# A change to a kernel

A Trainium2 kernel in raw Bass. Each change is traced through the code before it is run; then its result is given, and at the end why.

## The kernel

This version passes the check below. Parts that the changes do not touch are left out, as marked.

~~~python
from contextlib import ExitStack
import numpy as np
import concourse.bass as bass
from concourse import mybir
F32 = mybir.dt.float32
F32R = mybir.dt.float32r
I32 = mybir.dt.int32
U32 = mybir.dt.uint32
ALU = mybir.AluOpType
ACT = mybir.ActivationFunctionType
AX_X = mybir.AxisListType.X
P = 128
# ... lines 13 to 18 left out
def build(nc, x, adj, Wl, bl, Ws, bs, Wr, br, ln_w, ln_b,
          enc_w, enc_b, sw_w, sw_b, w1, b1, w2, b2, out):
    B, S, D = x.shape
    L = Wl.shape[0]
    C = D // P
    E, _, R = w1.shape
# ... lines 25 to 32 left out
    BATCH = 4
# ... lines 34 to 38 left out
    with ctx:
        def sb(name, shape, dt=F32, where=ctx):
            return where.enter_context(nc.sbuf_tensor(name, shape, dt))
        def sem(name):
            return ctx.enter_context(nc.semaphore(name))
# ... lines 44 to 46 left out
        bank = [ctx.enter_context(nc.psum_tensor(f"bank{k}", [P, 512], F32)) for k in range(8)]
# ... lines 48 to 62 left out
        route_done, route_w_made, route_made = sem("route_done"), sem("route_w_made"), sem("route_made")
        w2_cleared, w2_high_made, w2_spare_made, w2_low_made = map(sem, (
# ... lines 65 to 67 left out
        ids_made, pads_cleared, row_consts = sem("ids_made"), sem("pads_cleared"), sem("row_consts")
        ends_done, ends_ready, tiles_ready = sem("ends_done"), sem("ends_ready"), sem("tiles_ready")
        gnn_ctx = ExitStack()
        with gnn_ctx:
# ... lines 72 to 103 left out
            bn = ring_sb(2, "bn", [P, 6])
            mv = ring_sb(2, "mv", [P, 2])
# ... lines 106 to 112 stand in the diff
            enc_in = sb("enc_in", [P, C, R], F32, gnn_ctx)
            encT = sb("encT", [R, C, P], F32, gnn_ctx)
# ... lines 115 to 121 left out
            earlier = sb("earlier", [P, P], F32, gnn_ctx)
            minus_half = sb("minus_half", [P, 1], F32, gnn_ctx)
            route_w = sb("route_w", [P, C, E], F32, gnn_ctx)
# ... lines 125 to 145 left out
            x_loaded = [sem(f"x_loaded{k}") for k in range(2)]
            xres_loaded = sem("xres_loaded")
# ... lines 148 to 154 stand in the diff
            carried, first_added, second_added, third_added, counts_ready = map(sem, (
                "carried", "first_added", "second_added", "third_added", "counts_ready"))
            places_done, placed_done, dest_done, ids_done, ids_moved, dest_ready = map(sem, (
                "places_done", "placed_done", "dest_done", "ids_done", "ids_moved", "dest_ready"))
# ... lines 159 to 163 left out
            hT_done, hT_ready, hThi_ready, hTlo_ready = map(sem, ("hT_done", "hT_ready", "hThi_ready", "hTlo_ready"))
            scores_done, max_done, negmax_ready, exp_done = map(sem, ("scores_done", "max_done", "negmax_ready", "exp_done"))
            delta_ready, own_ready, deltaT_done, deltaThi_ready, deltaTlo_ready = map(sem, (
                "delta_ready", "own_ready", "deltaT_done", "deltaThi_ready", "deltaTlo_ready"))
            uphi_ready, downhi_ready, uplo_ready, downlo_ready = map(sem, (
                "uphi_ready", "downhi_ready", "uplo_ready", "downlo_ready"))
            denom_done, denomsq_done = map(sem, ("denom_done", "denomsq_done"))
            opened = sem("opened")
            selfseed_ready, leftseed_ready, rightseed_ready = map(sem, ("selfseed_ready", "leftseed_ready", "rightseed_ready"))
            self_done, left_done, right_done, ctx_done = map(sem, ("self_done", "left_done", "right_done", "ctx_done"))
            selfterm_ready, lefthi_ready, leftlo_ready, righthi_ready, rightlo_ready = map(sem, (
                "selfterm_ready", "lefthi_ready", "leftlo_ready", "righthi_ready", "rightlo_ready"))
            bn_done, stats_done, eps_added, scale_ready, centred, tail_done, relu_done = map(sem, (
                "bn_done", "stats_done", "eps_added", "scale_ready", "centred", "tail_done", "relu_done"))
            x1_ready = sem("x1_ready")
            hT_bank, turned_bank, score_bank = bank[0], bank[1], bank[7]
            left_bank, right_bank, self_bank = bank[2], bank[3], bank[4]
            ctx_banks = (bank[5], bank[6])
# ... lines 182 to 188 stand in the diff
            weight_banks = (bank[4], bank[5], bank[6])
            LAG = 2
            UNITS = L * B
# ... lines 192 to 194 left out
            TURN_LAG, LOGIT_LAG, CHOICE_LAG, PLACE_LAG, SCATTER_LAG = LAG + 2, LAG + 3, LAG + 4, LAG + 5, LAG + 6
            def place(s, l):
                if l == 0:
                    return s if isinstance(s, int) and s < LAG else s * 2 - LAG
                return s + B if isinstance(s, int) and s + LAG >= B else s * 2 + (LAG + 1)
            def known(s, l, key):
                return None if isinstance(s, int) and not 0 <= s < B else (s, l, key)
# ... lines 202 to 207 left out
            def second(i, key, half):
                if isinstance(i, int) and i < LAG:
# ... lines 210 to 214 left out
            def slots(i, key):
                for half in range(2):
                    u, w, v = around(i, key, half)
                    if u or (isinstance(i, int) and i == B + LAG and half == 0):
# ... lines 219 to 221 left out
            def number(u, half):
                n = place(u[0], u[1])
                return n, n % 2 if isinstance(n, int) else half
            def later(n):
                return not isinstance(n, int) or n > 0
# ... lines 227 to 236 left out
            def batch_end(i, key, lag):
                s = sample(i, key, lag)
                return s if s and s[1] % BATCH == BATCH - 1 else None
# ... lines 240 to 249 left out
            def after(s, batches):
                return not isinstance(s, int) or s >= batches * BATCH
# ... lines 252 to 260 left out
            with nc.Block() as block:
# ... lines 262 to 323 left out
                def _(pe):
                    def turn_h(v, n):
# ... lines 326 to 330 left out
                        if later(n):
                            pe.wait_ge(hThi_ready, n)
                        rows = h0 if l == 0 else h1[key % 2]
                        for c in range(C):
                            last = pe.transpose(hT_bank[:, c * P:(c + 1) * P], rows[:, c * P:(c + 1) * P], ident[:])
                        last.then_inc(hT_done, 1)
                    def scores(n):
# ... lines 338 to 340 left out
                        for c in range(C):
                            hc = hT[:, c * P:(c + 1) * P]
                            last = pe.matmul(score_bank[:, SCORES], hc, hc, start=(c == 0), stop=(c == C - 1))
                        last.then_inc(scores_done, 1)
                    def project(o, l, m, k):
                        for c in range(C):
                            hi, lo = hT_hi[k][:, c * P:(c + 1) * P], hT_lo[k][:, c * P:(c + 1) * P]
                            w_hi, w_lo = wT_hi[:, l, m, c, :], wT_lo[:, l, m, c, :]
                            pe.matmul(o, hi, w_hi, start=False, stop=False, skip_group_check=True)
                            pe.matmul(o, hi, w_lo, start=False, stop=False, skip_group_check=True)
                            last = pe.matmul(o, lo, w_hi, start=False, stop=(c == C - 1), skip_group_check=True)
                        return last
                    def project_self(u, n, k):
                        pe.wait_ge(hThi_ready, n + 1)
# ... lines 355 to 363 left out
                    def turn_delta(n):
                        pe.wait_ge(delta_ready, n + 1)
                        if isinstance(n, int) and n == 1:
                            pe.wait_ge(route_made, 1)
                        if later(n):
                            pe.wait_ge(deltaTlo_ready, n)
                        pe.transpose(turned_bank[:, TURNED], delta[:], ident[:]).then_inc(deltaT_done, 1)
                    def aggregate(n, k):
# ... lines 372 to 377 left out
                        pe.matmul(o, up_hi, left_hi[:], start=False, stop=False, skip_group_check=True)
                        pe.matmul(o, up_hi, left_lo[:], start=False, stop=False, skip_group_check=True)
                        pe.wait_ge(rightlo_ready, n + 1)
                        pe.wait_ge(downhi_ready, n + 1)
                        pe.matmul(o, down_hi, right_hi[:], start=False, stop=False, skip_group_check=True)
                        pe.matmul(o, down_hi, right_lo[:], start=False, stop=False, skip_group_check=True)
                        pe.wait_ge(uplo_ready, n + 1)
                        pe.matmul(o, up_lo, left_hi[:], start=False, stop=False, skip_group_check=True)
                        pe.wait_ge(downlo_ready, n + 1)
                        pe.matmul(o, down_lo, right_hi[:], start=False, stop=True, skip_group_check=True
                                  ).then_inc(ctx_done, 1)
                    def turn_x1_first(s, k, n):
# ... lines 390 to 418 stand in the diff
                        pe.wait_ge(one_hot_ready, s + 1)
                        if after(s, 1):
                            pe.wait_ge(placed_done, s + 1 - BATCH)
# ... lines 422 to 425 left out
                    def make_router():
                        pe.wait_ge(const_in, 16 * CONST_LOADS)
                        for c in range(C):
                            last = pe.transpose(setup_bank[0:R, c * P:(c + 1) * P], enc_in[:, c, :], ident[:])
                        last.then_inc(encT_done, 1)
# ... lines 431 to 436 left out
                    def turn_weights(l):
                        pe.wait_ge(wt_in[l], 16 * 3)
                        for m in range(3):
                            for dc in range(C):
# ... lines 441 to 443 left out
                                for oc in range(C):
                                    last = pe.transpose(weight_banks[n % 3][:, oc * P:(oc + 1) * P],
                                                        stage[:, m, l, oc, dc * P:(dc + 1) * P], ident[:])
                                last.then_inc(wT_done, 1)
                    def open_banks():
# ... lines 449 to 451 left out
                        for b in (left_bank, right_bank, self_bank, *ctx_banks):
                            last = pe.matmul(b[:, 0:D], ident_r[:], wT_hi[:, 0, 0, 0, :], start=True, stop=True)
                        last.then_inc(opened, 1)
                    def step(i, key):
                        for half, u, _, v, t in slots(i, key):
# ... lines 457 to 460 left out
                                project_right(u, n, odd)
# ... lines 462 to 473 stand in the diff
                                turn_h(t, n + 2)
                            if turning:
                                turn_x1_last(*turning, n + 2 if t else UNITS)
# ... lines 477 to 481 left out
                            if u and isinstance(i, int) and i == 0:
# ... lines 483 to 494 left out
                    pe.wait_ge(placed_done, B)
# ... lines 496 to 498 left out
                def _(act):
                    def exponentials(n, odd):
                        act.wait_ge(negmax_ready, n + 1)
                        act.activation(score_bank[:, EXPO], score_bank[:, SCORES], ACT.Exp, bias=neg_max[odd][:, 0:1],
                                       scale=float(D) ** -0.5, accum_out=exp_sum[odd][:, 0:1]).then_inc(exp_done, 1)
                    def seed_left(u, n):
                        if later(n):
                            act.wait_ge(leftlo_ready, n)
                            act.wait_ge(lefthi_ready, n)
                        act.copy(left_bank[:, 0:D], bias_rep[0][:, u[1], :]).then_inc(leftseed_ready, 1)
                    def seed_right(u, n):
                        if later(n):
                            act.wait_ge(rightlo_ready, n)
                            act.wait_ge(righthi_ready, n)
                        act.copy(right_bank[:, 0:D], bias_rep[2][:, u[1], :]).then_inc(rightseed_ready, 1)
                    def seed_self(u, n):
                        if later(n):
                            act.wait_ge(selfterm_ready, n)
                        act.copy(self_bank[:, 0:D], bias_rep[1][:, u[1], :]).then_inc(selfseed_ready, 1)
                    def self_term(n, odd):
                        act.wait_ge(self_done, n + 1)
                        act.wait_ge(own_ready, n + 1)
                        if not isinstance(n, int) or n > 1:
# ... lines 522 to 524 left out
                    def normalise_x(s, k):
                        act.wait_ge(ln1_scale_ready, s + 1)
                        if later(s):
# ... lines 528 to 530 left out
                    def high_left(n):
                        act.wait_ge(left_done, n + 1)
                        if later(n):
                            act.wait_ge(ctx_done, n)
                        act.copy(left_hi[:], left_bank[:, 0:D]).then_inc(lefthi_ready, 1)
                    def high_right(n):
                        act.wait_ge(right_done, n + 1)
                        act.copy(right_hi[:], right_bank[:, 0:D]).then_inc(righthi_ready, 1)
                    def high_deltaT(n):
                        act.wait_ge(deltaT_done, n + 1)
# ... lines 541 to 566 stand in the diff
                            act.wait_ge(odds_sum_done, s + 1 - BATCH)
                        act.activation(odds[:].rearrange("p t e -> p (t e)"), below[:].rearrange("p t e -> p (t e)"),
                                       ACT.Exp, scale=-1.0).then_inc(odds_ready, BATCH)
                    def split_w2(e, copy):
                        if copy == 0:
# ... lines 572 to 574 left out
                            act.copy(w2_spare_top[e % 2][R:P, :], w2_top[R:P, e, :].bitcast(F32)).then_inc(w2_spare_made, 1)
                        elif copy == 1:
                            act.copy(w2_spare_bottom[e % 2][R:P, :], w2_bottom[R:P, e, :].bitcast(F32)
                                     ).then_inc(w2_spare_made, 1)
                        elif copy == 2:
                            act.copy(w2_top[0:R, e, :], w2_top[0:R, e, :].bitcast(F32))
                        else:
                            act.wait_ge(w2_spare_made, 2 * (e + 1))
                            act.copy(w2_bottom[0:LOW, e, :], w2_bottom[0:LOW, e, :].bitcast(F32)).then_inc(w2_high_made, 1)
                    def high_weights(l):
                        for m in range(3):
                            for dc in range(C):
                                n = (l * 3 + m) * C + dc
                                act.wait_ge(wT_done, n + 1)
                                act.copy(wT_hi[:, l, m, dc, :], weight_banks[n % 3][:, 0:D]).then_inc(wT_hi_made, 1)
                    def step(i, key):
                        for half, u, _, v, t in slots(i, key):
                            n = passed(i)
                            finished = half == 1 and sample(i, key, LAG + 1)
                            turned_over = half == 0 and sample(i, key, LOGIT_LAG)
                            compared = half == 0 and batch_end(i, key, CHOICE_LAG)
                            if u:
                                n, odd = number(u, half)
                                exponentials(n, odd)
                                seed_left(u, n)
                                seed_right(u, n)
# ... lines 601 to 607 stand in the diff
                                seed_self(v, n + 1)
                            if w2_turn(i, half):
# ... lines 610 to 613 left out
                                relu(finished[0])
                            if u:
# ... lines 616 to 622 stand in the diff
                    act.dma_start(sw_in[:], sw_w).then_inc(const_in, 16)
# ... lines 624 to 635 stand in the diff
                @block.vector
                def _(dve):
                    def x_stats(s, k):
                        dve.wait_ge(x_loaded[k], 8 * (s - k) + 16)
                        if later(s):
                            dve.wait_ge(ln1_stats_done, s)
                        dve.bn_stats(ln1_bn[:], x_in[k][:]).then_inc(ln1_bn_done, 1)
                    def x_moments(s):
                        dve.wait_ge(ln1_bn_done, s + 1)
                        if later(s):
                            dve.wait_ge(ln1_scale_ready, s)
                        dve.nop(nofuse=True)
                        dve.bn_aggr(ln1_mv[:], ln1_bn[:]).then_inc(ln1_stats_done, 1)
                    def row_maximum(n, odd):
                        dve.wait_ge(scores_done, n + 1)
                        dve.tensor_reduce(row_max[odd][:], score_bank[:, SCORES], AX_X, ALU.max).then_inc(max_done, 1)
# ... lines 652 to 654 left out
                    def masked_sums(u, n, odd):
# ... lines 656 to 658 left out
                        if later(n):
                            dve.wait_ge(deltaT_done, n)
                        if not isinstance(n, int) or n > 1:
                            dve.wait_ge(denom_done, n - 1)
                            dve.wait_ge(selfterm_ready, n - 1)
                        dve.tensor_tensor_reduce(delta[:], score_bank[:, EXPO], adj_in[key % ADJS][:], 1.0, 0.0,
# ... lines 665 to 668 left out
                    def denominator(n, odd):
                        dve.wait_ge(delta_ready, n + 1)
                        if not isinstance(n, int) or n > 1:
# ... lines 672 to 682 left out
                    def centre(w, n, odd):
                        dve.wait_ge(stats_done, n + 1)
                        o = ctx_banks[odd][:, 0:D]
                        dve.scalar_tensor_tensor(o, o, mv[odd][:, 0:1], gamma[:, w[1], :],
                                                 ALU.subtract, ALU.mult).then_inc(centred, 1)
                    def scale_shift(w, n, odd):
# ... lines 689 to 695 left out
                        else:
                            if later(s):
# ... lines 698 to 701 left out
                    def low_left(n):
                        dve.wait_ge(lefthi_ready, n + 1)
                        dve.tensor_tensor(left_lo[:], left_bank[:, 0:D], left_hi[:].bitcast(F32), ALU.subtract
                                          ).then_inc(leftlo_ready, 1)
                    def low_right(n):
                        dve.wait_ge(righthi_ready, n + 1)
                        dve.tensor_tensor(right_lo[:], right_bank[:, 0:D], right_hi[:].bitcast(F32), ALU.subtract
                                          ).then_inc(rightlo_ready, 1)
                    def low_deltaT(n):
                        dve.wait_ge(deltaThi_ready, n + 1)
                        if later(n):
                            dve.wait_ge(downlo_ready, n)
                        dve.tensor_tensor(turned_lo[:], turned_bank[:, TURNED], turned_hi[:].bitcast(F32),
                                          ALU.subtract).then_inc(deltaTlo_ready, 1)
                    def residual(s, k):
                        dve.wait_ge(relu_done, s + 1)
                        dve.wait_ge(xres_loaded, 16 * (s + 1))
                        if not isinstance(s, int) or s >= RING:
                            dve.wait_ge(scattered[k], 16 // RING * (s - k))
                        dve.tensor_tensor(rows[:, k, 0:D], tail_out[:], x_res[:], ALU.add).then_inc(x1_ready, 1)
                    def low_weights(l):
                        for m in range(3):
                            for dc in range(C):
                                n = (l * 3 + m) * C + dc
                                dve.wait_ge(wT_hi_made, n + 1)
                                dve.tensor_tensor(wT_lo[:, l, m, dc, :], weight_banks[n % 3][:, 0:D],
                                                  wT_hi[:, l, m, dc, :].bitcast(F32),
                                                  ALU.subtract).then_inc(wT_lo_made, 1)
                    def x1_stats(s, k):
                        dve.wait_ge(x1_ready, s + 1)
                        if later(s):
                            dve.wait_ge(x1_stats_done, s)
                        dve.bn_stats(x1_bn[:], rows[:, k, 0:D]).then_inc(x1_bn_done, 1)
                        dve.wait_ge(x1_bn_done, s + 1)
                        if later(s):
# ... lines 737 to 745 stand in the diff
                        dve.tensor_tensor(neg_logits[:], logits_of.rearrange("p (t e) -> p t e", e=E),
                                          rows[:, first:first + BATCH, SCALE].unsqueeze(2).broadcast_to([P, BATCH, E]),
                                          ALU.mult).then_inc(logits_read, BATCH)
                        dve.wait_ge(logits_read, s + 1)
                        dve.tensor_tensor(neg_logits[:], neg_logits[:],
                                          route_nb[:].unsqueeze(1).broadcast_to([P, BATCH, E]), ALU.add
                                          ).then_inc(neg_ready, BATCH)
                    def compare_logits(s):
                        dve.wait_ge(neg_ready, s + 1)
                        dve.tensor_reduce(lowest[:], neg_logits[:], AX_X, ALU.min).then_inc(lowest_done, BATCH)
                        dve.wait_ge(lowest_done, s + 1)
                        if after(s, 1):
                            dve.wait_ge(odds_ready, s + 1 - BATCH)
                            dve.wait_ge(key_done, s + 1 - BATCH)
                        dve.tensor_tensor(below[:], neg_logits[:], lowest[:].unsqueeze(2).broadcast_to([P, BATCH, E]),
                                          ALU.subtract).then_inc(below_ready, BATCH)
                    def weigh(s, k):
# ... lines 763 to 766 left out
                        if after(s, 1):
# ... lines 768 to 773 left out
                    def choose(s):
# ... lines 775 to 777 left out
                        if after(s, 1):
# ... lines 779 to 782 left out
                    def read_places(s):
                        dve.wait_ge(places_done, s + 1)
                        if after(s, 1):
                            dve.wait_ge(dest_done, s + 1 - BATCH)
                        dve.tensor_tensor(placed[:], places_of.rearrange("p (t e) -> p t e", e=E), one_hot[:], ALU.mult
                                          ).then_inc(placed_done, BATCH)
# ... lines 789 to 796 left out
                    def destinations(s, k):
                        first = k - (BATCH - 1)
                        dve.wait_ge(ids_done, s + 1)
                        dve.wait_ge(placed_done, s + 1)
# ... lines 801 to 805 left out
                    def low_w2(e, part):
                        dve.wait_ge(w2_high_made, e + 1)
                        if part == 0:
                            dve.tensor_tensor(w2_top[R:P, e, :], w2_top[R:P, e, :].bitcast(F32),
                                              w2_spare_top[e % 2][R:P, :].bitcast(F32), ALU.subtract
                                              ).then_inc(w2_low_made, 1)
                        else:
                            dve.tensor_tensor(w2_bottom[LOW:P, e, :], w2_bottom[LOW:P, e, :].bitcast(F32),
                                              w2_spare_bottom[e % 2][LOW:P, :].bitcast(F32), ALU.subtract
                                              ).then_inc(w2_low_made, 1)
                    def tile_table():
# ... lines 817 to 820 left out
                        dve.tensor_tensor(o["held"][:], ends_of[0:1, :], o["bases"][:], ALU.subtract).then_inc(table, 1)
# ... lines 822 to 850 left out
                        dve.wait_ge(table, 12)
                        dve.tensor_scalar(tile_row[:], o["row"][:], float(TAIL), None, ALU.min).then_inc(tiles_ready, 1)
# ... lines 853 to 858 stand in the diff
                        dve.wait_ge(ident_made, 1)
                        dve.tensor_copy(ident_r[:], ident[:]).then_inc(ident_r_made, 1)
                    def centre_encoder():
# ... lines 862 to 867 left out
                        dve.tensor_scalar(encT[:], turned_enc.rearrange("r (c p) -> r c p", c=C), enc_mean[:, 0:1], None,
                                          ALU.subtract).then_inc(encT_made, 1)
                    def router():
                        dve.wait_ge(route_done, 1)
                        by_chunk = route_parts[:, 0:C * E].rearrange("p (c e) -> p c e", c=C)
                        dve.tensor_scalar(route_w[:], by_chunk, -1.0, None, ALU.mult).then_inc(route_w_made, 1)
# ... lines 874 to 887 stand in the diff
                            counted = half == 1 and batch_end(i, key, PLACE_LAG)
                            if half == 0 and isinstance(i, int) and i < LAG:
                                x_stats(i + 2, key % 2)
                                x_moments(i + 2)
# ... lines 892 to 897 stand in the diff
                                denominator(n, odd)
                            if w:
# ... lines 900 to 903 left out
                            if half == 0 and known(i + 2, 0, key + 2) and not (isinstance(i, int) and i < LAG):
# ... lines 905 to 910 left out
                            if w2_turn_before(i, half):
# ... lines 912 to 930 stand in the diff
                                choose(chosen[0])
# ... lines 932 to 943 left out
                    def first_steps(i, key):
                        step(i, key)
                        if isinstance(i, int) and i == 0:
# ... lines 947 to 955 left out
                def _(pool):
                    def split_hT(n, odd):
                        pool.wait_ge(hThi_ready, n + 1)
                        if not isinstance(n, int) or n > 1:
                            pool.wait_ge(right_done, n - 1)
                        pool.tensor_tensor(hT_lo[odd][:], hT[:], hT_hi[odd][:].bitcast(F32), ALU.subtract
                                           ).then_inc(hTlo_ready, 1)
                    def x1_scale(s, k):
                        pool.wait_ge(x1_stats_done, s + 1)
                        if later(s):
                            pool.wait_ge(x1_rstd_done, s)
                        pool.nop(nofuse=True)
# ... lines 968 to 1004 left out
                    def cut_high(n):
                        pool.wait_ge(deltaThi_ready, n + 1)
# ... lines 1007 to 1009 left out
                        pool.affine_select(out=deltaT_hi[:, 0:P], in_=turned_hi[:], compare_op=ALU.is_gt, fill=0.0,
                                           base=0, pattern=[[-1, P]], channel_multiplier=1).then_inc(uphi_ready, 1)
                        pool.affine_select(out=deltaT_hi[:, P:2 * P], in_=turned_hi[:], compare_op=ALU.is_gt, fill=0.0,
                                           base=0, pattern=[[1, P]], channel_multiplier=-1).then_inc(downhi_ready, 1)
                    def cut_low(n):
                        pool.wait_ge(deltaTlo_ready, n + 1)
                        pool.nop(nofuse=True)
                        pool.affine_select(out=deltaT_lo[:, 0:P], in_=turned_lo[:], compare_op=ALU.is_gt, fill=0.0,
                                           base=0, pattern=[[-1, P]], channel_multiplier=1).then_inc(uplo_ready, 1)
                        pool.affine_select(out=deltaT_lo[:, P:2 * P], in_=turned_lo[:], compare_op=ALU.is_gt, fill=0.0,
                                           base=0, pattern=[[1, P]], channel_multiplier=-1).then_inc(downlo_ready, 1)
# ... lines 1021 to 1037 left out
                    def x_scale(s):
# ... lines 1039 to 1048 left out
                        pool.nop(nofuse=True)
                        pool.tensor_scalar(ln1_shift[:], ln1_mv[:, 0:1], ln1_scale[:, 0:1], -1.0,
                                           ALU.mult, ALU.mult).then_inc(ln1_scale_ready, 1)
                    def step(i, key):
                        for half, u, w, _, t in slots(i, key):
                            if half == 0 and isinstance(i, int) and i < LAG:
# ... lines 1055 to 1061 left out
                            chosen = half == 0 and batch_end(i, key, PLACE_LAG)
# ... lines 1063 to 1069 left out
                            if half == 0 and known(i + 2, 0, key + 2) and not (isinstance(i, int) and i < LAG):
# ... lines 1071 to 1078 left out
                    pool.nop(nofuse=True)
                    pool.affine_select(out=ident[:], in_=ident[:], compare_op=ALU.not_equal, fill=1.0,
                                       base=0, pattern=[[-1, P]], channel_multiplier=1).then_inc(ident_made, 1)
                    x_scale(0)
                    split_hT(0, 0)
                    x_scale(1)
# ... lines 1085 to 1090 stand in the diff
                    pool.iota(ids[:], pattern=[[P, BATCH]], base=0, channel_multiplier=1,
                              allow_small_or_imprecise_dtypes=True).then_inc(ids_made, 1)
                    pool.wait_ge(pads_cleared, 1)
                    pool.iota(pads[:].bitcast(I32)[:, :, ID], pattern=[[1, T]], base=TOKENS, channel_multiplier=T
                              ).then_inc(pads_made, 1)
                    for name, pattern in (("starts", [[0, E], [TILE, TILES_OF]]), ("numbers", [[1, TILES], [0, E]]),
                                          ("bases", [[CAP, E]]), ("lower", [[1, E], [-1, E]])):
                        pool.iota(one_row[name][:], pattern=pattern, base=0, channel_multiplier=0,
                                  allow_small_or_imprecise_dtypes=True).then_inc(row_consts, 1)
                    pool.wait_ge(row_consts, 4)
                    pool.nop(nofuse=True)
# ... lines 1102 to 1105 left out
        with ffn_ctx:
# ... lines 1107 to 1121 left out
            n2_act_ready, n2_dve_ready, turned, first_copied, last_copied = map(sem, (
                "n2_act_ready", "n2_dve_ready", "turned", "first_copied", "last_copied"))
            w1_picked, b1_picked, hidden_done, gelu_ready, gelu_top_ready, gelu_bottom_ready = map(sem, (
# ... lines 1125 to 1142 left out
            with nc.Block() as block:
# ... lines 1144 to 1164 left out
                def _(pe):
                    def turn(j, k):
# ... lines 1167 to 1172 left out
                        for c in range(C):
                            o = first[:, c * TILE:(c + 1) * TILE] if c < 2 else last_bank[:, 0:TILE]
                            for t in range(T):
                                last = pe.transpose(o[:, t * P:(t + 1) * P],
                                                    n2_rows[k % 2][:, t, c * P:(c + 1) * P], ident[:])
                        last.then_inc(turned, 1)
                    def hidden(j, k):
# ... lines 1180 to 1185 left out
                        for c in range(C):
                            last = pe.matmul(o, w1_pick[k % 2][:, c, :, :].rearrange("p h r -> p (h r)"),
                                             n2T[k % 2][:, c, :], start=(c == 0), stop=(c == C - 1))
                        last.then_inc(hidden_done, 1)
# ... lines 1190 to 1212 left out
                def _(act):
# ... lines 1214 to 1220 left out
                    def pick_w1(j, k):
# ... lines 1222 to 1229 left out
                        act.copy(b1_pick[k % 2][:], b1_col[:, bass.ds(e, 1)]).then_inc(b1_picked, 1)
# ... lines 1231 to 1340 left out
~~~

## The check

Each version is built for the chip and then run in the instruction-level simulator with its race detector on. The run must end, and the outputs must be finite and agree with the reference within bounds. A version can fail by a data race, a semaphore race, a deadlock, NaN or inf, wrong values, a read of memory that it has not written, or a refusal by the build. The simulator fills memory that was never written with NaN and refuses most reads of bytes that still belong to an earlier tile.

## Change 1, to the kernel above

~~~diff
--- before.py
+++ after.py
@@ -106,7 +106,10 @@
             rows = sb("rows", [P, RING, WORDS], F32, gnn_ctx)
             row_words = rows[:].bitcast(I32)
             pads = sb("pads", [P, T, WORDS], F32, gnn_ctx)
-            x1T = sb("x1T", [P, D], F32, gnn_ctx)
+            x1T_hi, x1T_lo = (sb(n, [P, D], F32R, gnn_ctx) for n in ("x1T_hi", "x1T_lo"))
+            route_pair = sb("route_pair", [P, C, 2 * E], F32R, gnn_ctx)
+            logit_rows = sb("logit_rows", [P, P], F32, gnn_ctx)
+            pair_sums = sb("pair_sums", [P, BATCH, E], F32, gnn_ctx)
             x1_bn = sb("x1_bn", [P, 6], F32, gnn_ctx)
             x1_mv = sb("x1_mv", [P, 2], F32, gnn_ctx)
             x1_t = sb("x1_t", [P, 1], F32, gnn_ctx)
@@ -148,7 +151,9 @@
             adj_loaded = [sem(f"adj_loaded{k}") for k in range(ADJS)]
             x1_bn_done, x1_stats_done, x1_eps_added, x1_rstd_done, x1_scale_ready = map(sem, (
                 "x1_bn_done", "x1_stats_done", "x1_eps_added", "x1_rstd_done", "x1_scale_ready"))
-            x1T_done, x1T_ready, logits_done, logits_read = map(sem, ("x1T_done", "x1T_ready", "logits_done", "logits_read"))
+            x1T_done, x1Thi_ready, x1Tlo_ready, logits_done, rows_taken, logits_turned, logits_read = map(sem, (
+                "x1T_done", "x1Thi_ready", "x1Tlo_ready", "logits_done", "rows_taken", "logits_turned", "logits_read"))
+            sums_built = sem("sums_built")
             neg_ready, lowest_done, below_ready, odds_ready, odds_sum_done, prob_ready = map(sem, (
                 "neg_ready", "lowest_done", "below_ready", "odds_ready", "odds_sum_done", "prob_ready"))
             key_done, best_done, one_hot_ready = map(sem, ("key_done", "best_done", "one_hot_ready"))
@@ -182,7 +187,9 @@
             setup_bank = bank[1]
             SCORES, EXPO, TURNED = slice(0, P), slice(P, 2 * P), slice(0, P)
             TURNED_X1, TURNED_X1_LAST = slice(2 * P, 4 * P), slice(3 * P, 4 * P)
-            logits_of = score_bank[:, 2 * P:2 * P + BATCH * E]
+            PART = P // BATCH
+            logit_rows_of = hT_bank[0:2 * E, TURNED_X1_LAST]
+            logits_of = turned_bank[:, P:P + BATCH * E]
             places_of = score_bank[:, 2 * P + BATCH * E:2 * P + 2 * BATCH * E]
             ends_of = score_bank[:, 2 * P + 2 * BATCH * E:2 * P + 2 * BATCH * E + E]
             route_parts = setup_bank[:, C * P:C * P + (C + 1) * E]
@@ -390,29 +397,38 @@
                         pe.wait_ge(x1_ready, s + 1)
                         pe.wait_ge(deltaTlo_ready, n)
                         if later(s):
-                            pe.wait_ge(x1T_ready, s)
+                            pe.wait_ge(x1Tlo_ready, s)
                         for c in range(2):
                             pe.transpose(turned_bank[:, (2 + c) * P:(3 + c) * P], rows[:, k, c * P:(c + 1) * P], ident[:])
                     def turn_x1_last(s, k, n):
                         pe.wait_ge(hThi_ready, n)
+                        if later(s):
+                            pe.wait_ge(rows_taken, s)
                         pe.transpose(hT_bank[:, TURNED_X1_LAST], rows[:, k, 2 * P:3 * P], ident[:]).then_inc(x1T_done, 1)
                     def score_bank_free(n, u):
                         if u or n == UNITS:
                             pe.wait_ge(delta_ready, n + 1 if u else n)
                         else:
                             pe.wait_ge(exp_done, n + 1)
-                    def logits(s, k, n, u):
-                        pe.wait_ge(x1T_ready, s + 1)
-                        score_bank_free(n, u)
-                        if not u:
-                            pe.wait_ge(placed_done, (s - PLACE_LAG + LOGIT_LAG) // BATCH * BATCH)
-                        if not isinstance(s, int) or s >= BATCH:
-                            pe.wait_ge(logits_read, s - k % BATCH)
-                        o = logits_of[:, k % BATCH * E:(k % BATCH + 1) * E]
+                    def logits(s, k, n):
+                        pe.wait_ge(x1Thi_ready, s + 1)
+                        pe.wait_ge(x1Tlo_ready, s + 1)
+                        pe.wait_ge(hThi_ready, n)
                         for c in range(C):
-                            last = pe.matmul(o, x1T[:, c * P:(c + 1) * P], route_w[:, c, :],
-                                             start=(c == 0), stop=(c == C - 1))
+                            pe.matmul(logit_rows_of, route_pair[:, c, :], x1T_hi[:, c * P:(c + 1) * P],
+                                      start=(c == 0), stop=False, skip_group_check=True)
+                        for c in range(C):
+                            last = pe.matmul(logit_rows_of[0:E, :], route_pair[:, c, 0:E], x1T_lo[:, c * P:(c + 1) * P],
+                                             start=False, stop=(c == C - 1), skip_group_check=True)
                         last.then_inc(logits_done, 1)
+                    def turn_logits(s, k, n):
+                        pe.wait_ge(rows_taken, s + 1)
+                        pe.wait_ge(sums_built, 3)
+                        pe.wait_ge(deltaTlo_ready, n)
+                        if after(s, 1):
+                            pe.wait_ge(logits_read, s + 1 - BATCH)
+                        pe.matmul(logits_of, logit_rows[:], pair_sums[:].rearrange("p t e -> p (t e)"),
+                                  start=True, stop=True).then_inc(logits_turned, BATCH)
                     def places(s, k, n, u):
                         score_bank_free(n, u)
                         pe.wait_ge(counts_ready, s + 1)
@@ -462,12 +478,15 @@
                             turning = half == 1 and sample(i, key, TURN_LAG)
                             routed = half == 0 and sample(i, key, LOGIT_LAG)
                             counted = half == 1 and batch_end(i, key, PLACE_LAG)
+                            scored = half == 1 and batch_end(i, key, LOGIT_LAG)
                             if routed:
-                                logits(*routed, n, u)
+                                logits(*routed, n + 2 if t else UNITS)
                             if counted:
                                 places(*counted, n, u)
                             if turning:
                                 turn_x1_first(*turning, n)
+                            if scored:
+                                turn_logits(*scored, n)
                             if u:
                                 turn_delta(n)
                             if t:
@@ -541,26 +560,36 @@
                         if later(n):
                             act.wait_ge(downhi_ready, n)
                         act.copy(turned_hi[:], turned_bank[:, TURNED]).then_inc(deltaThi_ready, 1)
-                    def copy_hT(n, odd, l):
+                    def take_logits(s, k):
+                        act.wait_ge(logits_done, s + 1)
+                        if after(s, 1):
+                            act.wait_ge(logits_turned, s - k % BATCH)
+                        else:
+                            act.wait_ge(pads_cleared, 2)
+                        act.copy(logit_rows[k % BATCH * PART:k % BATCH * PART + 2 * E, :], logit_rows_of
+                                 ).then_inc(rows_taken, 1)
+                    def copy_hT(n, odd, l, routed):
                         kind = (ACT.Copy, ACT.Relu)[l]
                         act.wait_ge(hT_done, n + 1)
                         if later(n):
                             act.wait_ge(scores_done, n)
                             act.wait_ge(hTlo_ready, n)
                         act.activation(hT[:], hT_bank[:, 0:D], kind).then_inc(hT_ready, 1)
+                        if routed:
+                            take_logits(*routed)
                         if not isinstance(n, int) or n > 1:
                             act.wait_ge(right_done, n - 1)
                         act.activation(hT_hi[odd][:], hT_bank[:, 0:D], kind).then_inc(hThi_ready, 1)
                     def relu(s):
                         act.wait_ge(tail_done, place(s, 1) + 1)
                         act.activation(tail_out[:], tail_out[:], ACT.Relu).then_inc(relu_done, 1)
-                    def copy_x1T(s, n):
+                    def high_x1T(s, n):
                         act.wait_ge(x1T_done, s + 1)
                         act.wait_ge(deltaTlo_ready, n)
                         if later(s):
                             act.wait_ge(logits_done, s)
-                        act.copy(x1T[:, 2 * P:3 * P], hT_bank[:, TURNED_X1_LAST])
-                        act.copy(x1T[:, 0:2 * P], turned_bank[:, TURNED_X1]).then_inc(x1T_ready, 1)
+                        act.copy(x1T_hi[:, 2 * P:3 * P], hT_bank[:, TURNED_X1_LAST])
+                        act.copy(x1T_hi[:, 0:2 * P], turned_bank[:, TURNED_X1]).then_inc(x1Thi_ready, 1)
                     def route_odds(s):
                         act.wait_ge(below_ready, s + 1)
                         if after(s, 1):
@@ -601,7 +630,7 @@
                                 if half == (0 if isinstance(i, int) and i < LAG else 1) and known(i + 2, 0, key + 2):
                                     normalise_x(i + 2, key % 2)
                             if turned_over:
-                                copy_x1T(turned_over[0], n)
+                                high_x1T(turned_over[0], n)
                             if u:
                                 self_term(n, odd)
                             if v:
@@ -616,7 +645,9 @@
                                 high_right(n)
                                 high_deltaT(n)
                             if t:
-                                copy_hT(n + 2, odd, t[1])
+                                copy_hT(n + 2, odd, t[1], turned_over)
+                            elif turned_over:
+                                take_logits(*turned_over)
                             if compared:
                                 route_odds(compared[0])
                     act.dma_start(enc_in[:], enc_w.rearrange("(c p) r -> p c r", p=P)).then_inc(const_in, 16)
@@ -624,12 +655,12 @@
                     act.dma_start(encb_col[:], enc_b.rearrange("(r a) -> r a", a=1)).then_inc(const_in, 16)
                     act.dma_start(swb_all[:], sw_b.partition_broadcast(P)).then_inc(const_in, 16)
                     normalise_x(0, 0)
-                    copy_hT(0, 0, 0)
+                    copy_hT(0, 0, 0, None)
                     normalise_x(1, 1)
                     for l in range(L):
                         high_weights(l)
                     act.wait_ge(opened, 1)
-                    copy_hT(1, 1, 0)
+                    copy_hT(1, 1, 0, None)
                     act.wait_ge(bias_loaded, 16 * BIAS_LOADS)
                     seed_self((0, 0, 0), 0)
                     steps(act, step)
@@ -737,9 +768,15 @@
                             dve.wait_ge(x1_scale_ready, s)
                         dve.nop(nofuse=True)
                         dve.bn_aggr(x1_mv[:], x1_bn[:]).then_inc(x1_stats_done, 1)
+                    def low_x1T(s):
+                        dve.wait_ge(x1Thi_ready, s + 1)
+                        dve.tensor_tensor(x1T_lo[:, 2 * P:3 * P], hT_bank[:, TURNED_X1_LAST],
+                                          x1T_hi[:, 2 * P:3 * P].bitcast(F32), ALU.subtract)
+                        dve.tensor_tensor(x1T_lo[:, 0:2 * P], turned_bank[:, TURNED_X1],
+                                          x1T_hi[:, 0:2 * P].bitcast(F32), ALU.subtract).then_inc(x1Tlo_ready, 1)
                     def read_logits(s, k):
                         first = k - (BATCH - 1)
-                        dve.wait_ge(logits_done, s + 1)
+                        dve.wait_ge(logits_turned, s + 1)
                         dve.wait_ge(x1_rstd_done, s + 1)
                         if after(s, 1):
                             dve.wait_ge(below_ready, s + 1 - BATCH)
@@ -853,6 +890,7 @@
                     def constants():
                         dve.memset(w2_bottom[R:P, :, :].bitcast(F32), 0.0).then_inc(w2_cleared, 1)
                         dve.memset(pads[:], 0.0).then_inc(pads_cleared, 1)
+                        dve.memset(logit_rows[:], 0.0).then_inc(pads_cleared, 1)
                         dve.memset(ones[:], 1.0).then_inc(filled, 1)
                         for e in range(E):
                             dve.memset(counts[1][:, BATCH, e:e + 1], float(e * (CAP // P))).then_inc(filled, 1)
@@ -874,14 +912,17 @@
                         dve.tensor_tensor(route_nb[:], route_parts[:, C * E:(C + 1) * E], swb_all[:], ALU.add
                                           ).then_inc(route_w_made, 1)
                         dve.wait_ge(route_w_made, 2)
+                        dve.tensor_copy(route_pair[:, :, 0:E], route_w[:]).then_inc(route_w_made, 1)
+                        dve.wait_ge(route_w_made, 3)
+                        dve.tensor_tensor(route_pair[:, :, E:2 * E], route_w[:], route_pair[:, :, 0:E].bitcast(F32),
+                                          ALU.subtract)
                         dve.tensor_scalar(route_nb[:], route_nb[:], -1.0, None, ALU.mult).then_inc(route_made, 1)
                     def step(i, key):
                         for half, u, w, v, _ in slots(i, key):
                             finished = half == 1 and sample(i, key, LAG + 1)
                             measured = half == 1 and sample(i, key, TURN_LAG)
                             routed = half == 0 and sample(i, key, LOGIT_LAG)
-                            scored = half == 0 and batch_end(i, key, LOGIT_LAG)
-                            known_logits = half == 1 and batch_end(i, key, LOGIT_LAG)
+                            scored = half == 1 and batch_end(i, key, LOGIT_LAG)
                             weighed = half == 0 and batch_end(i, key, CHOICE_LAG)
                             chosen = half == 1 and batch_end(i, key, CHOICE_LAG)
                             numbered = half == 0 and batch_end(i, key, PLACE_LAG)
@@ -892,6 +933,8 @@
                             if u:
                                 n, odd = number(u, half)
                                 masked_sums(u, n, odd)
+                            if routed:
+                                low_x1T(routed[0])
                             if w:
                                 ctx_stats(*number(w, 1 - half))
                             if u:
@@ -912,19 +955,20 @@
                                 low_w2(*w2_turn_before(i, half))
                             if u:
                                 low_right(n)
+                            if scored:
+                                if u:
+                                    dve.wait_ge(deltaThi_ready, n + 1)
+                                read_logits(*scored)
+                            if u:
                                 low_deltaT(n)
-                            if routed and not u:
-                                dve.wait_ge(logits_done, routed[0] + 1)
                             if v:
                                 dve.wait_ge(scores_done, n + 2)
-                            if scored:
-                                read_logits(*scored)
                             if counted:
                                 read_places(counted[0])
                             if v:
                                 row_maximum(n + 1, 1 - odd)
-                            if known_logits:
-                                compare_logits(known_logits[0])
+                            if scored:
+                                compare_logits(scored[0])
                             if weighed:
                                 weigh(*weighed)
                             if chosen:
@@ -1085,6 +1129,16 @@
                     split_hT(1, 1)
                     for e in range(E):
                         pool.memset(rank[:, e:e + 1], float(E - e))
+                    pool.memset(pair_sums[:], 0.0).then_inc(sums_built, 1)
+                    pool.wait_ge(sums_built, 1)
+                    pool.nop(nofuse=True)
+                    for part in range(2):
+                        if part == 1:
+                            pool.wait_ge(sums_built, 2)
+                            pool.nop(nofuse=True)
+                        pool.affine_select(out=pair_sums[:], in_=pair_sums[:], compare_op=ALU.not_equal, fill=1.0,
+                                           base=-E * part, pattern=[[-PART, BATCH], [-1, E]], channel_multiplier=1
+                                           ).then_inc(sums_built, 1)
                     pool.wait_ge(filled, 1)
                     pool.affine_select(out=earlier[:], in_=ones[:], compare_op=ALU.is_gt, fill=0.0,
                                        base=0, pattern=[[1, P]], channel_multiplier=-1)
~~~

### Trace

1. Hunks, in order.
 - SBUF: `x1T` becomes `x1T_hi`, `x1T_lo` (F32R), plus `route_pair`, `logit_rows`, `pair_sums`.
 - Semaphores: `x1T_ready` is replaced by `x1Thi_ready`, `x1Tlo_ready`, `rows_taken`, `logits_turned`, `sums_built`.
 - PSUM: `logit_rows_of` is `hT_bank[0:2E, 384:512]`; `logits_of` moves from bank 7 to `turned_bank`, starting at column 128.
 - PE: `turn_x1_first` and `turn_x1_last` waits, a new `logits`, a new `turn_logits`, and their order in the step.
 - ACT: `take_logits`, `copy_hT` with a fourth argument, `high_x1T`.
 - DVE: `low_x1T`, `read_logits` moved before `low_deltaT`, a memset of `logit_rows`, the split of `route_w`.
 - Pool: builds `pair_sums`.

2. Shapes. `logits` takes lhsT `[128, 2E]` and rhs `[128, 128]`, giving `[2E, 128 tokens]`. Rows 0:E hold w_hi·x_hi, and the second loop adds w_hi·x_lo; rows E:2E hold w_lo·x_hi. `turn_logits` takes lhsT `logit_rows[128, 128]` and rhs `[128, 4E]`, giving tokens by (t, e). The select fills 1.0 where p = 32t + e, then where p = 32t + e + E. Those are exactly the two rows to sum, so the algebra holds except for the tiny lo·lo term. Columns run t*E+e, as `read_logits` rearranges them.

3. Accumulation bits. Does the `start=False` loop on rows 0:E add? The c=0 matmul has `start=True` and clears bank 0, quadrant 0; all later matmuls of the group follow on PE with nothing between. The Trainium skill's PSUM page says bits clear per bank × quadrant and then accumulate where set. Other users of `hT_bank` are transposes, with no open sum to lose. `turned_bank` likewise holds only transposes once the router setup is over, so `start=True` in `turn_logits` destroys no partial sum and leaves the data of columns 256:512 intact.

4. First bytes. `logit_rows` is cleared by `dve.memset(logit_rows[:], 0.0).then_inc(pads_cleared, 1)`, the second increment on one FIFO engine. `take_logits` for s=0..3 waits `pads_cleared, 2`, while Pool's `wait_ge(pads_cleared, 1)` is met by the `pads` memset, as before. Samples 0..3 write rows from 0, 32, 64 and 96. The rest stays zero, so no NaN enters the K=128 sum. `pair_sums` goes memset (1), select (2), select (3), each waited, and PE waits 3.

5. `route_pair`. The copy brings `route_w_made` to 3, which is waited before the subtraction. The low half carries no increment, but the `route_nb` instruction behind it increments `route_made`. The VectorE queue is strict FIFO, and PE waits `route_made` at `turn_delta(1)`, well before sample 0's `logits` at i=5. All writers produce F32R outputs, as the other hi/lo pairs do.

6. `hT_bank` in a middle trip, i=6 of a larger B. Half 0 is n=10, with routed s=1. ACT `high_x1T(1, 10)` waits `x1T_done` 2. DVE `low_x1T` waits `x1Thi_ready` 2. PE `logits` waits both copies at 2 and `hThi_ready` 12, so ACT's read for unit 11 is over. PE then runs `turn_h` for unit 12, and ACT waits `hT_done` 13. ACT reads h, then takes rows after `logits_done` 2, then increments `hThi_ready` to 13. PE's next `turn_h(13)` waits for that 13. Can `turn_x1_last` of s=2 overwrite untaken rows? It waits `rows_taken` 2, which `take_logits(1)` supplies. DVE's new read of this bank ends before PE writes it again, and ACT's next read follows PE's.

7. `turned_bank` in half 1 with u. PE `turn_logits(s,k,n)` waits `rows_taken`, `deltaTlo_ready` n and, from the second batch, `logits_read`. Then `turn_delta(n)` writes columns 0:128. Could DVE read logits while PE or ACT uses this bank? DVE first waits `deltaThi_ready, n + 1`, which puts PE's transpose and ACT's copy behind it. `low_deltaT(n)` follows on DVE, and the next PE transposes and ACT's `high_x1T` wait `deltaTlo_ready`. That places all of them after the logits read.

8. The drain has no `deltaThi` guard. Batch end B-5 is scored at i=B, half 1, where unit (B-2,1) should still supply u by `place`. Only B-1 is scored without u, at i=B+4. The last turning sample is B-1 at i=B+3, and its `high_x1T` and `low_x1T` come in half 0 of i=B+4, before `rows_taken` B lets `turn_logits` write. No later x1 transpose or ACT read touches bank 1. The body of `slots` is partly left out, but the old code used both halves too.

9. Reuse. x1T_hi: ACT waits `logits_done, s`. x1T_lo: DVE follows `x1Thi_ready`, which inherits that wait. `logit_rows`: s=4 waits `logits_turned` 4, s=7 also 4, s=8 waits 8; the increment is BATCH at each batch end, so this matches. `logits_of`: s=7 waits `logits_read` 4.

10. Deadlock. In half 0, PE `logits` needs DVE `low_x1T`. DVE passes `masked_sums(n)`, which needs ACT `exponentials(n)` and earlier results, then ACT `high_x1T`, which needs the previous half's `x1T_done` and `deltaTlo_ready` n. ACT's seeds precede it, so projections printed ahead of `logits` can run. None of these needs a PE item behind `logits`. In half 1, `turn_logits` needs ACT's half 0 `copy_hT(n+2)`. That needs `turn_h` and `scores` of half 0, already ahead in PE order. DVE's `read_logits` needs `turn_logits` and `turn_delta`, with `x1_rstd_done` from an earlier step. No cycle appears. With no t, `logits` waits `hThi_ready` UNITS, and all copies were issued by i=B-1.

11. Removed waits. The old `placed_done` and `score_bank_free` in `logits` guarded bank 7, which `logits` no longer writes. `places` keeps its own. The DVE `logits_done` wait without u guarded the same bank. In the drain, successive `places` wait `placed_done`, and the final use waits `placed_done, B`.

12. Legality. ACT copies 2E partitions from 0 to 0/32/64/96, each inside a quadrant if 2E ≤ 32, as the layout presumes. `low_x1T` has one PSUM and one SBUF input, within the VectorE limit. Pool touches only SBUF. SBUF growth is about 2.4 KB per partition; the total cannot be formed.

13. Weighing. The riskiest new access is DVE's read of `logits_of` in a bank PE and ACT also use; it is closed by `dve.wait_ge(deltaThi_ready, n + 1)` and by `low_deltaT` behind it. Remaining doubts are left-out schedule lines, a builder limit on narrow F32R operands on which the Trainium skill is silent, and routing near ties. The forecast is a pass.

Verdict before the run: it passes the check (chance of passing: 76 in 100).

### Result

The version passed the check. It also gave the right result on a Trainium2 chip.

## Why change 1 passed

A near version failed with a data race:

~~~text
PsumBankConflict: PSUM bank conflict (core 0): DVE READ(bank1) and the earlier PE WRITE(bank1) both use PSUM bank 1, partitions 0-31, and nothing orders them: the earlier instruction is PE instruction #742 and engine DVE is only synchronized with PE instructions through #741.
Prior Instruction I-2140 :  PE Matmult wait:S[deltaTlo_ready]>=15 out=[dt.float32@bank1_set:[[512, 128], [1, 128]]] in=[dt.float32@ident_set:[[128, 128], [1, 128]], dt.float32@delta_set:[[128, 128], [1, 128]]] start_tensor_calc=True stop_tensor_calc=True is_transpose=True tile_size=(128, 128) tile_position=(0, 0)  update:S[deltaT_done]++1
[cut]
~~~

From that version to this one:

~~~diff
--- before.py
+++ after.py
@@ -957,4 +957,6 @@
                                 low_right(n)
                             if scored:
+                                if u:
+                                    dve.wait_ge(deltaThi_ready, n + 1)
                                 read_logits(*scored)
                             if u:
~~~

The easiest place to break is the DVE read of `logits_of`, which now lies in `turned_bank` (bank 1). In half 1 PE issues `turn_logits` and then `turn_delta(n)`. Both write bank 1, and `logits_turned` covers only the first. The columns differ (0:128 against those from 128), but by the Trainium skill's PSUM page a collision goes by bank and quadrant, and the checker's message applies bank and partitions too.

In this version `dve.wait_ge(deltaThi_ready, n + 1)` stands before `read_logits`. ACT raises that count after `high_deltaT` has waited for `deltaT_done`, so both PE's transpose and ACT's read have ended. Later writers wait `deltaTlo_ready`, which `low_deltaT` raises behind the read on DVE. No cycle arises: `turn_delta(n)` needs `delta_ready` from `masked_sums`, earlier on DVE, and `deltaTlo_ready` n from the previous unit.

The near version lacks only that guard. Its message names a PE transpose of `delta` waiting `deltaTlo_ready`>=15, which is `turn_delta(15)`. Unit 15 is half 1 of i=8, where sample 3, the first batch end, is scored. DVE was ordered with PE only through #741, likely the `turn_logits` matmul just before #742. The DVE read is likely `read_logits`, since the message does not name its instruction.

The trace in hindsight. Step 7 decided it: it asked about this bank and closed it with the line that the near version lacks. Its count holds for n=15, where the guard waits for 16. Step 8 rests on the left-out body of `slots`, and step 10's freedom from a cycle on left-out schedule lines. Step 12 presumes 2E ≤ 32 and a value of E that is not printed. The simulator pass settles the open doubts about deadlock, the build's acceptance of the F32R operands and the routing values for the tested input. The separate chip run gave the right result there.

To carry over. When a result moves into a PSUM bank that another stream uses, check that every write PE issues to that bank and quadrant after the producing matmul, even in disjoint columns, is ordered with the result's reader: either the reader waits for it, as well as for the producer, or that write waits for the read.
